# A change to a kernel

A Trainium2 kernel in raw Bass. Each change is traced through the code before it is run; then its result is given, and at the end why.

## The inputs

The reference program's inputs, by name, type and shape:

~~~text
L0_attn_h: float32 [4, 1024, 128]
L0_attn_ln_w: float32 [2, 128]
L0_attn_ln_b: float32 [2, 128]
L0_attn_Wk: float32 [2, 128, 128]
L0_attn_Wv: float32 [2, 128, 128]
L0_attn_Wr: float32 [2, 128, 128]
L0_attn_Wo: float32 [2, 128, 128]
L0_ffn_router_w: float32 [128, 8]
L0_ffn_router_b: float32 [8]
L0_ffn_w_c_fc: float32 [8, 128, 512]
L0_ffn_b_c_fc: float32 [8, 1, 512]
L0_ffn_w_gate: float32 [8, 128, 512]
L0_ffn_b_gate: float32 [8, 1, 512]
L0_ffn_w_c_proj: float32 [8, 512, 128]
L0_ffn_b_c_proj: float32 [8, 1, 128]
~~~

## The kernel

This version passes the check below. Parts that the changes do not touch are left out, as marked.

~~~python
from contextlib import ExitStack
import numpy as np
import concourse.bass as bass
from concourse import mybir
ALU = mybir.AluOpType
ACT = mybir.ActivationFunctionType
AX = mybir.AxisListType
F32 = mybir.dt.float32
F32R = mybir.dt.float32r
BF16 = mybir.dt.bfloat16
U32 = mybir.dt.uint32
P = 128
B, T, L = 4, 1024, 2
TILES = T // P
HT = TILES // 2
HALF = HT * P
E, K, H = 8, 2, 512
HC = H // P
CAP = int(1.2 * K * T // E)
COLS = CAP + CAP % 2
PART = 104
PARTS = 3
SLOTS = PART * PARTS
GROUPS = -(-E * SLOTS // (4 * P))
ROWS = GROUPS * 4 * P
POINTS = E * HC
FAR = float(1 << 20)
EPS = 1e-5
DECAY = 0.95
assert CAP <= COLS <= SLOTS and L == 2 and K == 2
# ... lines 31 to 58 stand in the diff
TENSOR_ROUTE = {1: [("turn", 4)], 2: [("logits", 0)], 3: [("turn", 5)], 4: [("logits", 1)], 6: [("count", 0)]}
SCALAR_MIX = {9: [("turned", 0)], 10: [("kr", 0)], 11: [("turned", 1)], 12: [("kr", 1)],
              17: [("turned", 2)], 18: [("kr", 2)], 19: [("turned", 3)], 20: [("kr", 3)]}
SCALAR_ROUTE = {1: [("turned", 4)], 3: [("turned", 5)], 5: [("lead", 0)]}
VECTOR_MIX = {5: [("stats", 0), ("stats", 1)], 7: [("norm", 0)], 8: [("norm", 1)], 11: [("mix", 0)], 12: [("mix", 1)],
              13: [("add", 0), ("stats", 2)], 15: [("add", 1), ("stats", 3), ("norm", 2)], 16: [("norm", 3)],
              19: [("mix", 2)], 20: [("mix", 3)], 21: [("add", 2), ("stats", 4)], 23: [("add", 3), ("stats", 5)]}
VECTOR_ROUTE = {0: [("norm", 4), ("norm", 5)], 3: [("top", 0)], 4: [("top", 1), ("choice", 0)], 6: [("rows", 0)]}
VECTOR_COMBINE = {6: [("gather_sum", 0)], 8: [("final_norm", 0)], 10: [("gather_sum", 1)], 13: [("final_norm", 1)]}
POOL_MIX = {6: [("rstd", 0), ("rstd", 1)], 14: [("rstd", 2)], 15: [("rstd", 3)], 17: [("skip_sum", 0)],
            22: [("rstd", 4), ("rstd", 5)]}
POOL_ROUTE = {5: [("shares", 0)], **{10 + j: [("scatter", j)] for j in range(8)}}
POOL_COMBINE = {**{1 + j: [("gather", j)] for j in range(8)}, 7: [("final_rstd", 0), ("gather", 6)],
                11: [("final_rstd", 1)]}
# ... lines 73 to 81 stand in the diff
    return b > 0
def time_mix_moe(nc, h, ln_w, ln_b, Wk, Wv, Wr, Wo, router_w, router_b, w_fc, b_fc, w_gate, b_gate,
                 w_proj, b_proj, out):
    with ExitStack() as ctx:
        def sb(name, shape, dt=F32):
            return ctx.enter_context(nc.sbuf_tensor(name, shape, dt))
        def sem(name):
            return ctx.enter_context(nc.semaphore(name))
        ident = sb("ident", [P, P])
        upto = sb("upto", [P, P], BF16)
        ones = sb("ones", [P, P], BF16)
        decay = sb("decay", [P, HALF])
        power = sb("power", [P, HT])
        expert_id = sb("expert_id", [P, TILES * K * E])
        expert_base = sb("expert_base", [P, TILES * K * E])
        lnw_sb = sb("lnw_sb", [P, L])
        lnb_sb = sb("lnb_sb", [P, L])
        w_mix = sb("w_mix", [P, 4 * L, P])
        router_sb = sb("router_sb", [P, E])
        rbias_sb = sb("rbias_sb", [P, E])
        fc_hi = sb("fc_hi", [P, E, H], F32R)
        fc_lo = sb("fc_lo", [P, E, H], F32R)
        gate_hi = sb("gate_hi", [P, E, H], F32R)
        gate_lo = sb("gate_lo", [P, E, H], F32R)
        proj_sb = sb("proj_sb", [P, E, HC, P])
        bfc_sb = sb("bfc_sb", [P, E, HC])
        bgate_sb = sb("bgate_sb", [P, E, HC])
        bproj_sb = sb("bproj_sb", [P, E, P])
# ... lines 110 to 112 left out
        stats = sb("stats", [P, 2, 3, TILES, 6])
        moments = sb("moments", [P, 2, 3, TILES, 2])
        shifted = sb("shifted", [P, 2, 3, TILES])
        rstd = sb("rstd", [P, 2, 3, TILES])
        normT = sb("normT", [P, T])
        kv_sb = sb("kv_sb", [P, T])
        state = sb("state", [P, T])
        mixed = sb("mixed", [P, T])
# ... lines 121 to 134 left out
        row_from = sb("row_from", [P, RING, TILES * K], U32)
# ... lines 136 to 142 left out
        picked = sb("picked", [P, TILES, K, P])
        w_raw = picked[:, 0:L * 2, :, :].rearrange("p (w l) k d -> p (w l k) d", l=L)
        w_in = prod[:, :, :, :].rearrange("p r c s -> p r (c s)")[:, :, 0:2 * H]
        y_stats = sb("y_stats", [P, TILES, 6])
        y_moments = sb("y_moments", [P, TILES, 2])
        y_shifted = sb("y_shifted", [P, TILES])
        y_rstd = sb("y_rstd", [P, TILES])
# ... lines 150 to 159 stand in the diff
        bproj_in = sem("bproj_in")
        x_loaded = [sem(f"x_loaded{i}") for i in range(2)]
        weights_turned = sem("weights_turned")
# ... lines 163 to 169 left out
        turned_sb = [sem("turned_sb"), sem("turned_sb_last")]
# ... lines 171 to 173 left out
        k_copied = sem("k_copied")
        r_copied = sem("r_copied")
        kv_made = sem("kv_made")
# ... lines 177 to 181 left out
        logits_made = sem("logits_made")
        logits_copied = sem("logits_copied")
# ... lines 184 to 191 left out
        rows_made = sem("rows_made")
# ... lines 193 to 199 left out
        slots_loaded = [sem(f"slots_loaded{g}") for g in range(GROUPS)]
        slots_turned = sem("slots_turned")
        slots_high = sem("slots_high")
        slots_copied = sem("slots_copied")
        weights_high = sem("weights_high")
        weights_split = sem("weights_split")
# ... lines 206 to 228 left out
        def _(sp):
            def load_x(b):
                if b >= 2:
                    sp.wait_ge(normed_made[1], nth(b - 2, 2, 2))
                sp.dma_start(x_in[:, b % 2, :, :], h_view[b]).then_inc(x_loaded[b % 2], 16)
            def load_expert(e):
                if e >= 2:
                    sp.wait_ge(weights_split, e - 1)
                sp.dma_start(w_in[:, e % 2, 0:H], w_gate[e]).then_inc(expert_weights_in[e % 2], 16)
                sp.dma_start(w_in[:, e % 2, H:2 * H], w_fc[e]).then_inc(expert_weights_in[e % 2], 16)
            def load_slots(b, groups):
                for g in groups:
                    if g == 0:
                        sp.wait_ge(scattered, nth(b, 16 * TILES * K, 16 * TILES * K))
                        if later(b):
                            sp.wait_ge(slots_turned, nth(b - 1, GROUPS, GROUPS))
                        else:
                            sp.wait_ge(rows_zeroed, 16 * GROUPS)
                    elif g >= SLOT_RING:
                        sp.wait_ge(slots_turned, nth(b, GROUPS, g - SLOT_RING + 1))
                    sp.dma_start(slot_x[:, g % SLOT_RING, :, :], slot_view[g]).then_inc(slots_loaded[g], 16)
            def store_expert(b, e):
                if e == 0 and later(b):
                    for i in range(2):
                        sp.wait_ge(gathered[i], nth(b - 1, 16 * TILES, 16 * TILES))
                sp.wait_ge(o_copied, nth(b, E, e + 1))
                i = (b * E + e) % OUT_RING
                sp.dma_start(expert_view[e], o_sb[:, i, :, :]).then_inc(o_stored[i], 16)
            def store_out(b):
                for i in range(2):
                    sp.wait_ge(y_normed, nth(b, 2, i + 1))
                    sp.dma_start(out_view[b][:, HT * i:HT * i + HT, :],
                                 picked[:, HT * i:HT * i + HT, 0, :]).then_inc(out_stored, 16)
            def period(b):
                for e in range(E):
                    store_expert(b, e)
                    if e == 1 and b + 3 < B:
# ... lines 266 to 268 left out
                    if e == 4 and b + 1 < B:
                        load_slots(b + 1, range(SLOT_RING))
                if b + 1 < B:
                    load_slots(b + 1, range(SLOT_RING, GROUPS))
            load_x(0)
# ... lines 274 to 287 stand in the diff
            store_out(B - 1)
            sp.wait_ge(out_stored, nth(B, 32, 0))
        @block.tensor
        def _(pe):
# ... lines 292 to 331 stand in the diff
            def out(b, n):
                c = step(b, n)
                pe.wait_ge(mixed_made, c)
# ... lines 335 to 338 left out
                for j in range(HT):
                    mm = nc.tensor.matmul(ps_o[:, P * j:P * j + P],
                                          mixed[:, HALF * (n % 2) + P * j:HALF * (n % 2) + P * j + P],
                                          w_mix[:, 3 * L + n // 2, :], start=True, stop=True)
# ... lines 343 to 367 stand in the diff
                    rest = TILES - 1 - j
                    for k in range(K):
                        nc.tensor.matmul(counts[:, j + 1:TILES, k, :], ones[:, :],
                                         chosen[:, j:j + 1, k, :].to_broadcast([P, rest, E]),
                                         start=False, stop=False, skip_group_check=True)
                for j in range(TILES):
                    mm = nc.tensor.matmul(counts[:, :, 1, :], ones[:, :],
                                          chosen[:, j:j + 1, 0, :].to_broadcast([P, TILES, E]),
                                          start=False, stop=(j == TILES - 1), skip_group_check=True)
                mm.then_inc(counts_made, 1)
            stages = {"turn": turn, "kvr": kvr, "out": out, "logits": logits, "count": count}
# ... lines 379 to 387 stand in the diff
                    if later(b):
                        pe.wait_ge(slots_copied, nth(b - 1, GROUPS, GROUPS))
                elif g >= 3:
                    pe.wait_ge(slots_copied, nth(b, GROUPS, g - 2))
                    if b + 1 < B:
                        if g == 3:
                            pe.wait_ge(turned_sb[1], step(b + 1, 5))
                        else:
                            pe.wait_ge(rows_made, b + 2)
                for j in range(4):
                    mm = nc.tensor.transpose(bank[g % 3][:, P * j:P * j + P], slot_x[:, g % SLOT_RING, j, :], ident[:, :])
                mm.then_inc(slots_turned, 1)
            def hidden_pair(b, e, j):
                c = e * HC + j
                cols = slice(e * SLOTS, e * SLOTS + COLS)
                chunk = slice(P * j, P * j + P)
                if j == 0:
# ... lines 405 to 410 stand in the diff
                    ps = pair[c % 2][which][:, 0:COLS]
                    nc.tensor.matmul(ps, hi[:, e, chunk], slotT_hi[:, cols], start=True, stop=False)
                    nc.tensor.matmul(ps, hi[:, e, chunk], slotT_lo[:, cols], start=False, stop=False)
                    nc.tensor.matmul(ps, lo[:, e, chunk], slotT_hi[:, cols], start=False, stop=True).then_inc(made, 1)
            def project(b, e):
                pe.wait_ge(hidden_made, nth(b, 2 * E, 2 * e + 2))
                if not later(b) and e == 0:
                    pe.wait_ge(proj_in, 16 * E)
                if e or later(b):
                    pe.wait_ge(o_copied, nth(b, E, e))
                pe.wait_ge(x_added, outs[0])
                for i in range(PARTS):
                    for c in range(HC):
                        mm = nc.tensor.matmul(ps_o[0:PART, P * i:P * i + P],
                                              hidden[:, e % 2, c, PART * i:PART * i + PART], proj_sb[:, e, c, :],
                                              start=(c == 0), stop=(c == HC - 1))
                mm.then_inc(o_made, 1)
                projects[0] += 1
            def period(b):
                for point in range(POINTS):
# ... lines 431 to 434 left out
                    if b + 1 < B:
                        for name, n in TENSOR_ROUTE.get(point, ()):
                            stages[name](b + 1, n)
                    if point in (7, 8):
                        turn_slots(b, point - 4)
                    if b + 2 < B:
                        for name, n in TENSOR_MIX.get(point, ()):
                            stages[name](b + 2, n)
                project(b, E - 1)
                if b + 1 < B:
                    for g in range(3):
                        turn_slots(b + 1, g)
            pe.wait_ge(consts_made, 6)
            pe.wait_ge(mix_weights_in, 16 * 4)
            for i in range(4 * L):
# ... lines 450 to 456 stand in the diff
                turn_slots(0, g)
            for b in range(B):
                period(b)
        @block.scalar
        def _(act):
            def turned(b, n):
# ... lines 463 to 492 stand in the diff
                    act.wait_ge(share_made, nth(b - 1, 1, 1))
                nc.scalar.activation(gap_t[:, :], gap[:, :], ACT.Tanh, scale=0.5).then_inc(gap_turned, 1)
            stages = {"turned": turned, "kr": kr, "lead": lead}
            def copy_slots(b, g):
                act.wait_ge(slots_turned, nth(b, GROUPS, g + 1))
                if later(b):
                    act.wait_ge(h_made, nth(b - 1, POINTS, POINTS))
                nc.scalar.activation(slotT_hi[:, 4 * P * g:4 * P * g + 4 * P], bank[g % 3][:, :], ACT.Copy)\
                  .then_inc(slots_high, 1)
            def high(e, _):
                act.wait_ge(expert_weights_in[e % 2], 32 * (e // 2 + 1))
                nc.scalar.activation(gate_hi[:, e, :], w_in[:, e % 2, 0:H], ACT.Copy)
                nc.scalar.activation(fc_hi[:, e, :], w_in[:, e % 2, H:2 * H], ACT.Copy).then_inc(weights_high, 1)
# ... lines 506 to 511 stand in the diff
                                     bias=bgate_sb[:, e, j:j + 1]).then_inc(g_copied, 1)
            def silu(b, e, i):
                act.wait_ge(prod_made, nth(b, POINTS, e * HC + 2 * i + 2))
                if e >= 2 or later(b):
# ... lines 516 to 518 left out
            stages["high"] = high
            def period(b):
                for point in range(POINTS):
# ... lines 522 to 527 left out
                    if b + 1 < B:
                        for name, n in SCALAR_ROUTE.get(point, ()):
                            stages[name](b + 1, n)
                    if point in (7, 8):
                        copy_slots(b, point - 4)
                    if b + 2 < B:
                        for name, n in SCALAR_MIX.get(point, ()):
                            stages[name](b + 2, n)
                silu(b, E - 1, 1)
                if b + 1 < B:
                    for g in range(3):
                        copy_slots(b + 1, g)
# ... lines 540 to 554 stand in the diff
                                     bank[i][:, :].rearrange("p (w d) -> p w d", w=4), ACT.Copy)\
                  .then_inc(weights_copied, 1)
            for name, b, n in SCALAR_HEAD:
                stages[name](b, n)
            for g in range(3):
                copy_slots(0, g)
            for b in range(B):
                period(b)
        @block.vector
        def _(dve):
            def source_of(b, n):
                return (x_in, x_mid, x_in)[n // 2][:, b % 2, :, :]
            def stats_of(b, n):
                norm, half = divmod(n, 2)
                r, last = b % 2, n // 4
                if n == 0:
                    dve.wait_ge(x_loaded[r], 16 * (b // 2 + 1))
                if norm > 0:
                    dve.wait_ge(x_added, step(b, n - 2))
                if b >= 2:
                    dve.wait_ge(normed_made[last], step(b - 2, n))
                for j in range(HT * half, HT * half + HT):
                    i = nc.vector.bn_stats(stats[:, r, norm, j, :], source_of(b, n)[:, j, :])
                i.then_inc(stats_made[last], 1)
                dve.wait_ge(stats_made[last], step(b, n))
                for j in range(HT * half, HT * half + HT):
                    i = nc.vector.bn_aggr(moments[:, r, norm, j, :], stats[:, r, norm, j, :])
                i.then_inc(moments_made[last], 1)
            def norm_of(b, n):
                norm, half = divmod(n, 2)
                r, last = b % 2, n // 4
                dve.wait_ge(rstd_made[last], step(b, n))
                if not last and step(b, n) > 2:
                    dve.wait_ge(turned_ps[0], step(b, n) - 2)
                if last and b >= RING:
                    dve.wait_ge(y_made, nth(b - RING, 2, 2))
                dve.wait_ge(moments_made[last], step(b, n))
                dst = x_ln[:, b % RING, :, :] if last else normed
                for j in range(HT * half, HT * half + HT):
                    i = nc.vector.tensor_scalar(dst[:, j, :], source_of(b, n)[:, j, :], moments[:, r, norm, j, 0:1],
                                                rstd[:, r, norm, j:j + 1], ALU.subtract, ALU.mult)
                i.then_inc(normed_made[last], 1)
            def mix(b, n):
                lo, hi = HALF * (n % 2), HALF * (n % 2) + HALF
# ... lines 599 to 605 stand in the diff
                nc.vector.tensor_tensor_scan(state[:, lo:hi], decay[:, :], kv_sb[:, lo:hi],
                                             state[:, lo - 1:lo] if n % 2 else 0.0, ALU.mult, ALU.add)\
                  .then_inc(state_made, 1)
                dve.wait_ge(r_copied, c)
                dve.wait_ge(state_made, c)
                nc.vector.scalar_tensor_tensor(mixed[:, lo:hi], mixed[:, lo:hi], 1.0, state[:, lo:hi],
                                               ALU.add, ALU.mult).then_inc(mixed_made, 1)
            def add(b, n):
                layer, half = divmod(n, 2)
                tiles = slice(HT * half, HT * half + HT)
                src = x_in[:, b % 2, tiles, :]
                dve.wait_ge(out_made, step(b, n))
                if layer == 0:
                    if b >= 2:
                        dve.wait_ge(skip_made, b - 1)
                        dve.wait_ge(normed_made[0], step(b - 2, 2 + half))
                    dst = x_mid[:, b % 2, tiles, :]
                else:
                    dve.wait_ge(skip_made, b + 1)
# ... lines 625 to 636 stand in the diff
                nc.vector.tensor_tensor(slotT_lo[:, cols], bank[g % 3][:, :], slotT_hi[:, cols].bitcast(F32),
# ... lines 638 to 649 stand in the diff
                if later(b):
                    dve.wait_ge(gap_made, nth(b - 1, 1, 1))
                for j in tiles:
                    i = nc.vector.max(top_v[:, j, :], logit[:, j, :])
                i.then_inc(top_made, 1)
                dve.wait_ge(top_made, nth(b, 2, half + 1))
                if later(b):
# ... lines 657 to 660 left out
            def choice(b, _):
                dve.wait_ge(top_made, nth(b, 2, 2))
                if later(b):
                    dve.wait_ge(gap_turned, nth(b - 1, 1, 1))
                nc.vector.tensor_tensor(gap[:, :], top_v[:, :, 0:1].rearrange("p j o -> p (j o)"),
                                        top_v[:, :, 1:2].rearrange("p j o -> p (j o)"), ALU.subtract)\
                  .then_inc(gap_made, 1)
                dve.wait_ge(top_index_made, nth(b, 2, 2))
                if later(b):
                    dve.wait_ge(chosen_made, nth(b - 1, 1, 1))
                nc.vector.tensor_copy(top_f[:, :, :], top_i[:, :, 0:K]).then_inc(top_copied, 1)
                dve.wait_ge(top_copied, nth(b, 1, 1))
                dve.wait_ge(consts_made, 6)
                if later(b):
                    dve.wait_ge(rows_made, nth(b - 1, 1, 1))
                nc.vector.tensor_tensor(
                    chosen[:, :, :, :].rearrange("p j k e -> p (j k) e"),
                    expert_id[:, :].rearrange("p (c e) -> p c e", e=E),
# ... lines 679 to 685 stand in the diff
                nc.vector.scalar_tensor_tensor(row_in[:, :], counts, float(CAP), expert_base[:, :],
                                               ALU.min, ALU.add).then_inc(rows_step, 1)
                nc.vector.tensor_scalar(row_far[:, :], counts, float(CAP), FAR, ALU.is_gt, ALU.mult)\
                  .then_inc(rows_step, 1)
                dve.wait_ge(rows_step, nth(b, 5, 2))
                nc.vector.tensor_tensor(row_both[:, 0, :, :], row_in[:, :].rearrange("p (c e) -> p c e", e=E),
                                        picks, ALU.mult).then_inc(rows_step, 1)
                nc.vector.tensor_tensor(row_far[:, :], row_far[:, :], row_in[:, :], ALU.add).then_inc(rows_step, 1)
                dve.wait_ge(rows_step, nth(b, 5, 4))
                nc.vector.tensor_tensor(row_both[:, 1, :, :], row_far[:, :].rearrange("p (c e) -> p c e", e=E),
                                        picks, ALU.mult).then_inc(rows_step, 1)
                dve.wait_ge(rows_step, nth(b, 5, 5))
                nc.vector.tensor_reduce(row_f[:, :, :].rearrange("p w c -> p (w c)"),
                                        row_both[:, :, :, :].rearrange("p w c e -> p (w c) e"), AX.X, ALU.add)\
# ... lines 700 to 703 left out
                        dve.wait_ge(gathered[i], nth(b - RING, 16 * TILES, 16 * TILES))
                if later(b):
                    dve.wait_ge(scattered, nth(b - 1, 16 * TILES * K, 16 * TILES * K))
# ... lines 707 to 713 stand in the diff
                for j in range(HT * half, HT * half + HT):
                    i = nc.vector.scalar_tensor_tensor(picked[:, j, 0, :], picked[:, j, 0, :], share[:, b % RING, j, 0:1],
                                                       x_ln[:, b % RING, j, :], ALU.mult, ALU.add)
                i.then_inc(part_made, 1)
                dve.wait_ge(part_made, nth(b, 2, half + 1))
                for j in range(HT * half, HT * half + HT):
                    i = nc.vector.scalar_tensor_tensor(picked[:, j, 1, :], picked[:, j, 1, :], share[:, b % RING, j, 1:2],
                                                       picked[:, j, 0, :], ALU.mult, ALU.add)
                i.then_inc(y_made, 1)
                dve.wait_ge(y_made, nth(b, 2, half + 1))
                for j in range(HT * half, HT * half + HT):
                    i = nc.vector.bn_stats(y_stats[:, j, :], picked[:, j, 1, :])
                i.then_inc(y_stats_made, 1)
                dve.wait_ge(y_stats_made, nth(b, 2, half + 1))
                for j in range(HT * half, HT * half + HT):
                    i = nc.vector.bn_aggr(y_moments[:, j, :], y_stats[:, j, :])
                i.then_inc(y_moments_made, 1)
            def final_norm(b, half):
                dve.wait_ge(y_rstd_made, nth(b, 2, half + 1))
                dve.wait_ge(y_moments_made, nth(b, 2, half + 1))
                for j in range(HT * half, HT * half + HT):
                    i = nc.vector.tensor_scalar(picked[:, j, 0, :], picked[:, j, 1, :], y_moments[:, j, 0:1],
                                                y_rstd[:, j:j + 1], ALU.subtract, ALU.mult)
                i.then_inc(y_normed, 1)
            combine_stages = {"gather_sum": gather_sum, "final_norm": final_norm}
            def product(b, e, j):
# ... lines 740 to 745 stand in the diff
                                               gate_s[:, c % 2, :], ALU.add, ALU.mult).then_inc(prod_made, 1)
            def copy_out(b, e):
                dve.wait_ge(o_made, nth(b, E, e + 1))
                dve.wait_ge(bproj_in, 16)
# ... lines 750 to 752 left out
                nc.vector.tensor_tensor(o_sb[:, c % OUT_RING, :, :],
                                        ps_o[0:PART, 0:PARTS * P].rearrange("p (i d) -> p i d", d=P),
                                        bproj_sb[0:PART, e:e + 1, :].to_broadcast([PART, PARTS, P]), ALU.add)\
                  .then_inc(o_copied, 1)
            def period(b):
                for point in range(POINTS):
                    e, j = divmod(point, HC)
                    if b < B:
# ... lines 761 to 779 left out
            nc.vector.memset(decay[:, :], DECAY).then_inc(vector_consts, 1)
# ... lines 781 to 789 left out
        def _(pool):
            def rstd_of(b, n):
                norm, half = divmod(n, 2)
                r, last = b % 2, n // 4
                tiles = slice(HT * half, HT * half + HT)
                pool.wait_ge(moments_made[last], step(b, n))
                nc.gpsimd.tensor_scalar(shifted[:, r, norm, tiles],
                                        moments[:, r, norm, tiles, 1:2].rearrange("p j o -> p (j o)"),
                                        EPS, None, ALU.add).then_inc(shifted_made[last], 1)
                pool.wait_ge(shifted_made[last], step(b, n))
                nc.gpsimd.tensor_tensor(rstd[:, r, norm, tiles], shifted[:, r, norm, tiles], power[:, :], ALU.pow)\
                  .then_inc(rstd_made[last], 1)
            def skip_sum(b, _):
                pool.wait_ge(x_added, step(b, 1))
                nc.gpsimd.tensor_tensor(x_in[:, b % 2, :, :], x_in[:, b % 2, :, :], x_mid[:, b % 2, :, :], ALU.add)\
                  .then_inc(skip_made, 1)
            def shares(b, _):
# ... lines 807 to 809 left out
                nc.gpsimd.tensor_scalar(share[:, b % RING, :, 0:1].rearrange("p j o -> p (j o)"), gap_t[:, :], 0.5, 0.5,
                                        ALU.mult, ALU.add)
                nc.gpsimd.tensor_scalar(share[:, b % RING, :, 1:2].rearrange("p j o -> p (j o)"), gap_t[:, :], -0.5, 0.5,
                                        ALU.mult, ALU.add).then_inc(share_made, 1)
            def scatter(b, j):
                if j == 0:
                    pool.wait_ge(rows_made, nth(b, 1, 1))
                    pool.wait_ge(normed_made[1], step(b, 5))
                    if later(b):
                        for g in range(GROUPS):
                            pool.wait_ge(slots_loaded[g], nth(b - 1, 16, 16))
                    else:
                        pool.wait_ge(rows_zeroed, 16 * GROUPS)
                for k in range(K):
                    c = j * K + k
                    nc.gpsimd.indirect_dma_start(
# ... lines 826 to 832 stand in the diff
                    for i in range(OUT_RING):
                        pool.wait_ge(o_stored[i], 16 * stored(b, i))
                    if later(b):
# ... lines 836 to 841 stand in the diff
                        out=picked[:, j, k, :], out_offset=None, in_=expert_rows,
                        in_offset=bass.IndirectOffsetOnAxis(ap=row_from[:, b % RING, c:c + 1], axis=0),
                        bounds_check=E * SLOTS - 1, oob_is_err=False).then_inc(gathered[half], 16)
            def final_rstd(b, half):
                tiles = slice(HT * half, HT * half + HT)
                pool.wait_ge(y_moments_made, nth(b, 2, half + 1))
                if later(b):
                    pool.wait_ge(y_normed, nth(b - 1, 2, 2))
                nc.gpsimd.tensor_scalar(y_shifted[:, tiles],
                                        y_moments[:, tiles, 1:2].rearrange("p j o -> p (j o)"),
                                        EPS, None, ALU.add).then_inc(y_shifted_made, 1)
# ... lines 853 to 868 left out
            nc.gpsimd.memset(ident[:, :], 0.0).then_inc(pool_consts, 1)
            nc.gpsimd.memset(ones[:, :], 1.0).then_inc(consts_made, 1)
            nc.gpsimd.memset(power[:, :], -0.5).then_inc(consts_made, 1)
            nc.gpsimd.memset(upto[:, :], 1.0).then_inc(pool_consts, 1)
# ... lines 873 to 902 left out
~~~

## The check

Each version is built for the chip and then run in the instruction-level simulator with its race detector on. The run must end, and the outputs must be finite and agree with the reference within bounds. A version can fail by a data race, a semaphore race, a deadlock, NaN or inf, wrong values, a read of memory that it has not written, or a refusal by the build. The simulator fills memory that was never written with NaN and refuses most reads of bytes that still belong to an earlier tile.

## Change 1, to the kernel above

~~~diff
--- before.py
+++ after.py
@@ -31,28 +31,29 @@
 RING = 3
 OUT_RING = 3
 SLOT_RING = 3
-MIX_ORDER = [(b, n) for layer in range(L) for b in range(2) for n in (2 * layer, 2 * layer + 1)] + \
-            [(b, n) for b in range(2, B) for n in range(4)]
-TENSOR_HEAD = [("turn", 0, 0), ("kvr", 0, 0), ("turn", 0, 1), ("kvr", 0, 1), ("turn", 1, 0), ("kvr", 1, 0), ("out", 0, 0),
-               ("turn", 1, 1), ("kvr", 1, 1), ("out", 0, 1), ("turn", 0, 2), ("kvr", 0, 2), ("out", 1, 0),
-               ("turn", 0, 3), ("kvr", 0, 3), ("out", 1, 1), ("turn", 1, 2), ("kvr", 1, 2), ("out", 0, 2),
-               ("turn", 1, 3), ("kvr", 1, 3), ("out", 0, 3), ("turn", 0, 4), ("logits", 0, 0), ("out", 1, 2),
-               ("turn", 0, 5), ("logits", 0, 1), ("out", 1, 3), ("count", 0, 0)]
-SCALAR_HEAD = [("turned", 0, 0), ("kr", 0, 0), ("turned", 0, 1), ("kr", 0, 1), ("turned", 1, 0), ("kr", 1, 0),
-               ("turned", 1, 1), ("kr", 1, 1), ("turned", 0, 2), ("kr", 0, 2), ("turned", 0, 3), ("kr", 0, 3),
-               ("turned", 1, 2), ("kr", 1, 2), ("turned", 1, 3), ("kr", 1, 3), ("turned", 0, 4), ("turned", 0, 5),
-               ("lead", 0, 0)] + [("high", e, 0) for e in range(8)]
-VECTOR_HEAD = [("stats", 0, 0), ("stats", 0, 1), ("norm", 0, 0), ("norm", 0, 1), ("stats", 1, 0), ("stats", 1, 1),
-               ("norm", 1, 0), ("mix", 0, 0), ("norm", 1, 1), ("mix", 0, 1), ("add", 0, 0), ("stats", 0, 2),
-               ("mix", 1, 0), ("norm", 0, 2), ("add", 0, 1), ("stats", 0, 3), ("mix", 1, 1), ("norm", 0, 3),
-               ("add", 1, 0), ("stats", 1, 2), ("mix", 0, 2), ("norm", 1, 2), ("add", 1, 1), ("stats", 1, 3),
-               ("mix", 0, 3), ("norm", 1, 3), ("add", 0, 2), ("stats", 0, 4), ("mix", 1, 2), ("norm", 0, 4),
-               ("add", 0, 3), ("stats", 0, 5), ("mix", 1, 3), ("norm", 0, 5), ("top", 0, 0), ("add", 1, 2),
-               ("stats", 1, 4), ("top", 0, 1), ("choice", 0, 0), ("add", 1, 3), ("stats", 1, 5), ("rows", 0, 0)] + \
-              [("low", e, 0) for e in range(8)]
-POOL_HEAD = [("rstd", 0, 0), ("rstd", 0, 1), ("rstd", 1, 0), ("rstd", 1, 1), ("rstd", 0, 2), ("rstd", 0, 3),
-             ("skip_sum", 0, 0), ("rstd", 1, 2), ("rstd", 1, 3), ("rstd", 0, 4), ("skip_sum", 1, 0), ("rstd", 0, 5),
-             ("shares", 0, 0)] + [("scatter", 0, j) for j in range(8)] + [("rstd", 1, 4), ("rstd", 1, 5)]
+TENSOR_HEAD = [("turn", 0, 0), ("kvr", 0, 0), ("turn", 0, 1), ("kvr", 0, 1), ("out", 0, 0), ("turn", 0, 2),
+               ("out", 0, 1), ("kvr", 0, 2), ("turn", 0, 3), ("kvr", 0, 3), ("turn", 1, 0), ("kvr", 1, 0),
+               ("out", 0, 2), ("out", 0, 3), ("turn", 1, 1), ("turn", 0, 4), ("kvr", 1, 1), ("turn", 0, 5),
+               ("logits", 0, 0), ("logits", 0, 1), ("out", 1, 0), ("count", 0, 0), ("out", 1, 1), ("turn", 1, 2),
+               ("kvr", 1, 2), ("turn", 1, 3), ("kvr", 1, 3), ("out", 1, 2), ("out", 1, 3)]
+SCALAR_HEAD = [("turned", 0, 0), ("kr", 0, 0), ("turned", 0, 1), ("kr", 0, 1), ("high", 0, 0), ("high", 1, 0),
+               ("turned", 0, 2), ("kr", 0, 2), ("turned", 0, 3), ("kr", 0, 3), ("high", 2, 0), ("turned", 1, 0),
+               ("kr", 1, 0), ("high", 3, 0), ("turned", 1, 1), ("turned", 0, 4), ("kr", 1, 1), ("turned", 0, 5),
+               ("high", 4, 0), ("lead", 0, 0), ("high", 5, 0), ("high", 6, 0), ("turned", 1, 2), ("kr", 1, 2),
+               ("high", 7, 0), ("turned", 1, 3), ("kr", 1, 3)]
+VECTOR_HEAD = [("stats", 0, 0), ("stats", 0, 1), ("norm", 0, 0), ("norm", 0, 1),
+               ("mix", 0, 0), ("mix", 0, 1), ("add", 0, 0), ("stats", 0, 2), ("add", 0, 1), ("norm", 0, 2),
+               ("stats", 0, 3), ("norm", 0, 3), ("stats", 1, 0), ("stats", 1, 1), ("norm", 1, 0), ("norm", 1, 1), ("mix", 0, 2), ("mix", 0, 3), ("add", 0, 2),
+               ("stats", 0, 4), ("mix", 1, 0), ("add", 0, 3), ("norm", 0, 4), ("stats", 0, 5), ("mix", 1, 1),
+               ("norm", 0, 5), ("top", 0, 0), ("top", 0, 1), ("choice", 0, 0), ("add", 1, 0), ("stats", 1, 2),
+               ("rows", 0, 0), ("add", 1, 1), ("stats", 1, 3), ("norm", 1, 2), ("norm", 1, 3), ("mix", 1, 2),
+               ("mix", 1, 3), ("add", 1, 2), ("stats", 1, 4), ("add", 1, 3), ("stats", 1, 5)]
+POOL_HEAD = [("rstd", 0, 0), ("rstd", 0, 1), ("low", 0, 0), ("low", 1, 0),
+             ("rstd", 0, 2), ("rstd", 0, 3), ("rstd", 1, 0), ("rstd", 1, 1), ("skip_sum", 0, 0), ("low", 2, 0), ("rstd", 0, 4), ("low", 3, 0),
+             ("rstd", 0, 5), ("low", 4, 0), ("shares", 0, 0), ("low", 5, 0), ("rstd", 1, 2), ("rstd", 1, 3),
+             ("scatter", 0, 0), ("scatter", 0, 1), ("low", 6, 0), ("low", 7, 0), ("skip_sum", 1, 0), ("scatter", 0, 2),
+             ("scatter", 0, 3), ("scatter", 0, 4), ("scatter", 0, 5), ("scatter", 0, 6), ("scatter", 0, 7),
+             ("rstd", 1, 4), ("rstd", 1, 5)]
 TENSOR_MIX = {9: [("turn", 0)], 10: [("kvr", 0)], 11: [("turn", 1)], 12: [("kvr", 1)], 13: [("out", 0)],
               15: [("out", 1)], 17: [("turn", 2)], 18: [("kvr", 2)], 19: [("turn", 3)], 20: [("kvr", 3)],
               21: [("out", 2)], 23: [("out", 3)]}
@@ -73,9 +74,11 @@
 def nth(b, per, k):
     return b * per + k
 def step(b, n):
-    return MIX_ORDER.index((b, n)) + 1 if n < 4 else nth(b, 2, n - 3)
+    return nth(b, 4, n + 1) if n < 4 else nth(b, 2, n - 3)
 def mixed_by(b):
-    return 4 * max(b + 1, 2)
+    return 4 * (max(b, 1) + 1)
+def banks_between(b):
+    return 2 if b < 2 else 1
 def stored(b, i):
     return len([c for c in range(E * (b + 1)) if c % OUT_RING == i])
 def later(b):
@@ -150,10 +153,19 @@
         pair = [[ctx.enter_context(nc.psum_tensor(f"pair{i}{n}", [P, 512], F32)) for n in "gh"] for i in range(2)]
         ps_o = ctx.enter_context(nc.psum_tensor("ps_o", [P, 512], F32))
         bank = [ctx.enter_context(nc.psum_tensor(f"bank{i}", [P, 512], F32)) for i in range(3)]
+        def mix_banks(b, n):
+            if banks_between(b) == 2 and n % 2:
+                return pair[0][0], pair[0][1], pair[1][0]
+            return bank
+        def route_banks(b):
+            return (pair[1][1],) * 3 if b == 0 else bank
+        def route_turned(b):
+            return picked[:, HT:TILES, :, :].rearrange("p j k d -> p (j k d)") if b == 0 else normT
         slot_rows = nc.dram_tensor("slot_rows", [ROWS, P], F32, kind="Internal").ap()
         expert_rows = nc.dram_tensor("expert_rows", [E * SLOTS, P], F32, kind="Internal").ap()
         consts_made = sem("consts_made")
         mix_weights_in = sem("mix_weights_in")
+        ln_in = sem("ln_in")
         small_in = sem("small_in")
         expert_weights_in = [sem(f"expert_weights_in{i}") for i in range(2)]
         proj_in = sem("proj_in")
@@ -274,14 +286,23 @@
             load_x(1)
             load_expert(0)
             load_expert(1)
+            sp.dma_start(router_sb[:, :], router_w).then_inc(small_in, 16)
+            sp.dma_start(rbias_sb[:, :], router_b.partition_broadcast(P)).then_inc(small_in, 16)
             sp.wait_ge(zeroed, 1)
             for g in range(GROUPS):
                 sp.dma_start(slot_view[g], slot_x[:, 0, :, :]).then_inc(rows_zeroed, 16)
+            load_expert(2)
+            load_expert(3)
+            with nc.allow_non_contiguous_dma("per-feature columns"):
+                sp.dma_start(bfc_sb[:, :, :], b_fc.rearrange("e a (c p) -> p e (a c)", p=P)).then_inc(small_in, 16)
+                sp.dma_start(bgate_sb[:, :, :], b_gate.rearrange("e a (c p) -> p e (a c)", p=P)).then_inc(small_in, 16)
+            for e in range(4, E):
+                load_expert(e)
+            sp.dma_start(bproj_sb[:, :, :], b_proj.rearrange("e a d -> (e a d)").partition_broadcast(P))\
+              .then_inc(bproj_in, 16)
             for e in range(E):
                 sp.dma_start(proj_sb[:, e, :, :], w_proj[e].rearrange("(c p) d -> p c d", p=P)).then_inc(proj_in, 16)
             load_x(2)
-            for e in range(2, E):
-                load_expert(e)
             load_slots(0, range(GROUPS))
             for b in range(B):
                 period(b)
@@ -292,40 +313,43 @@
             def turn(b, n):
                 last = n // 4
                 pe.wait_ge(normed_made[last], step(b, n))
-                if not last and step(b, n) > 1:
-                    pe.wait_ge(r_copied, step(b, n) - 1)
+                between = banks_between(b)
+                if not last and step(b, n) > between:
+                    pe.wait_ge(r_copied, step(b, n) - between)
                 if n == 0 and b >= 2:
                     pe.wait_ge(turned_sb[1], step(b - 1, 5))
                     pe.wait_ge(slots_copied, nth(b - 2, GROUPS, 4))
-                if n == 4:
+                if n == 4 and later(b):
                     pe.wait_ge(r_copied, mixed_by(b))
-                    if later(b):
-                        pe.wait_ge(slots_copied, nth(b - 1, GROUPS, 1))
+                    pe.wait_ge(slots_copied, nth(b - 1, GROUPS, 1))
                 if n == 5:
                     pe.wait_ge(turned_sb[1], step(b, 4))
                 source = x_ln[:, b % RING, :, :] if last else normed
+                ps = (route_banks(b) if last else mix_banks(b, n))[0]
                 for j in range(HT):
-                    mm = nc.tensor.transpose(bank[0][:, P * j:P * j + P], source[:, HT * (n % 2) + j, :], ident[:, :])
+                    mm = nc.tensor.transpose(ps[:, P * j:P * j + P], source[:, HT * (n % 2) + j, :], ident[:, :])
                 mm.then_inc(turned_ps[last], 1)
             def kvr(b, n):
                 half = slice(HALF * (n % 2), HALF * (n % 2) + HALF)
                 layer = n // 2
                 c = step(b, n)
+                between = banks_between(b)
+                ps_r, ps_k, ps_v = mix_banks(b, n)
                 pe.wait_ge(turned_sb[0], c)
-                if c > 1:
-                    pe.wait_ge(k_copied, c - 1)
+                if c > between:
+                    pe.wait_ge(k_copied, c - between)
                 if n == 0 and b >= 2:
                     pe.wait_ge(rows_made, b)
                     pe.wait_ge(slots_copied, nth(b - 2, GROUPS, 5))
-                nc.tensor.matmul(bank[1][:, :], w_mix[:, layer, :], normT[:, half], start=True, stop=True)\
+                nc.tensor.matmul(ps_k[:, :], w_mix[:, layer, :], normT[:, half], start=True, stop=True)\
                   .then_inc(k_made, 1)
-                if c > 1:
-                    pe.wait_ge(kv_made, c - 1)
+                if c > between:
+                    pe.wait_ge(kv_made, c - between)
                 if n == 0 and b >= 2:
                     pe.wait_ge(logits_copied, nth(b - 1, 2, 2))
-                nc.tensor.matmul(bank[2][:, :], w_mix[:, L + layer, :], normT[:, half], start=True, stop=True)\
+                nc.tensor.matmul(ps_v[:, :], w_mix[:, L + layer, :], normT[:, half], start=True, stop=True)\
                   .then_inc(v_made, 1)
-                nc.tensor.matmul(bank[0][:, :], w_mix[:, 2 * L + layer, :], normT[:, half], start=True, stop=True)\
+                nc.tensor.matmul(ps_r[:, :], w_mix[:, 2 * L + layer, :], normT[:, half], start=True, stop=True)\
                   .then_inc(r_made, 1)
             outs = [0]
             projects = [0]
@@ -343,25 +367,29 @@
                 mm.then_inc(out_made, 1)
                 outs[0] += 1
             def logits(b, half):
+                pe.wait_ge(small_in, 16 * 4)
                 pe.wait_ge(turned_sb[1], step(b, 4 + half))
-                if half == 0:
+                if not later(b):
+                    pe.wait_ge(turned_sb[1], step(b, 5))
+                elif half == 0:
                     pe.wait_ge(kv_made, mixed_by(b))
-                    if later(b):
-                        pe.wait_ge(slots_copied, nth(b - 1, GROUPS, 3))
+                    pe.wait_ge(slots_copied, nth(b - 1, GROUPS, 3))
                 else:
                     pe.wait_ge(logits_copied, nth(b, 2, 1))
                 for j in range(HT):
-                    mm = nc.tensor.matmul(bank[2][:, E * j:E * j + E],
-                                          normT[:, HALF * half + P * j:HALF * half + P * j + P],
+                    t = HT * half + j
+                    mm = nc.tensor.matmul(route_banks(b)[2][:, E * t:E * t + E], route_turned(b)[:, P * t:P * t + P],
                                           router_sb[:, :], start=True, stop=True)
                 mm.then_inc(logits_made, 1)
             def count(b, _):
                 pe.wait_ge(chosen_made, nth(b, 1, 1))
-                pe.wait_ge(k_copied, mixed_by(b))
-                if later(b):
+                if later(b):
+                    pe.wait_ge(k_copied, mixed_by(b))
                     pe.wait_ge(slots_copied, nth(b - 1, GROUPS, 2))
-                counts = bank[1][:, 0:TILES * K * E].rearrange("p (j k e) -> p j k e", k=K, e=E)
-                nc.tensor.matmul(bank[1][:, 0:TILES * K * E], upto[:, :],
+                else:
+                    pe.wait_ge(logits_copied, nth(b, 2, 2))
+                counts = route_banks(b)[1][:, 0:TILES * K * E].rearrange("p (j k e) -> p j k e", k=K, e=E)
+                nc.tensor.matmul(route_banks(b)[1][:, 0:TILES * K * E], upto[:, :],
                                  chosen[:, :, :, :].rearrange("p j k e -> p (j k e)"),
                                  start=True, stop=False, skip_group_check=True)
                 for j in range(TILES - 1):
@@ -379,9 +407,9 @@
             def turn_slots(b, g):
                 pe.wait_ge(slots_loaded[g], nth(b, 16, 16))
                 if g == 0:
-                    pe.wait_ge(r_copied, min(mixed_by(b + 1), 4 * B) if later(b) else mixed_by(b))
-                    pe.wait_ge(k_copied, min(mixed_by(b + 1), 4 * B) if later(b) else mixed_by(b))
-                    pe.wait_ge(kv_made, min(mixed_by(b + 1), 4 * B) if later(b) else mixed_by(b))
+                    pe.wait_ge(r_copied, min(mixed_by(b + 1), 4 * B) if later(b) else mixed_by(0))
+                    pe.wait_ge(k_copied, min(mixed_by(b + 1), 4 * B) if later(b) else mixed_by(0))
+                    pe.wait_ge(kv_made, min(mixed_by(b + 1), 4 * B) if later(b) else mixed_by(0))
                     pe.wait_ge(turned_sb[1], step(b, 5))
                     pe.wait_ge(rows_made, b + 1)
                     pe.wait_ge(logits_copied, nth(b, 2, 2))
@@ -405,6 +433,10 @@
                     pe.wait_ge(slots_copied, nth(b, GROUPS, (e * SLOTS + COLS - 1) // (4 * P) + 1))
                     if not later(b):
                         pe.wait_ge(weights_split, e + 1)
+                if c == 0 and not later(b):
+                    for read in (r_copied, k_copied, kv_made):
+                        pe.wait_ge(read, nth(1, 4, 4))
+                    pe.wait_ge(rows_made, 1)
                 if c >= 2 or later(b):
                     pe.wait_ge(prod_made, nth(b, POINTS, c - 1))
                 for which, (hi, lo, made) in enumerate(((gate_hi, gate_lo, g_made), (fc_hi, fc_lo, h_made))):
@@ -450,7 +482,6 @@
                 mm = nc.tensor.transpose(bank[i // 4][:, P * (i % 4):P * (i % 4) + P], w_raw[:, i, :], ident[:, :])
             mm.then_inc(weights_turned, 1)
             pe.wait_ge(weights_copied, 2)
-            pe.wait_ge(small_in, 16 * 6)
             for name, b, n in TENSOR_HEAD:
                 stages[name](b, n)
             for g in range(3):
@@ -463,30 +494,32 @@
                 half = n % 2
                 last = n // 4
                 act.wait_ge(turned_ps[last], step(b, n))
-                if last:
+                if last and later(b):
                     act.wait_ge(r_made, mixed_by(b) - 1 + half)
-                elif step(b, n) > 2:
+                elif not last and step(b, n) > 2:
                     act.wait_ge(r_made, step(b, n) - 2)
                 if n < 2 and b >= 2:
                     act.wait_ge(logits_made, nth(b - 1, 2, half + 1))
-                dst = normT[:, HALF * half:HALF * half + HALF]
+                if last and not later(b):
+                    act.wait_ge(weights_turned, 1)
+                tokens = slice(HALF * half, HALF * half + HALF)
                 if not last:
-                    nc.scalar.activation(dst, bank[0][:, :], ACT.Identity, bias=lnb_sb[:, n // 2:n // 2 + 1],
+                    nc.scalar.activation(normT[:, tokens], mix_banks(b, n)[0][:, :], ACT.Identity, bias=lnb_sb[:, n // 2:n // 2 + 1],
                                          scale=lnw_sb[:, n // 2:n // 2 + 1]).then_inc(turned_sb[0], 1)
                 else:
-                    nc.scalar.activation(dst, bank[0][:, :], ACT.Copy).then_inc(turned_sb[1], 1)
+                    nc.scalar.activation(route_turned(b)[:, tokens], route_banks(b)[0][:, :], ACT.Copy).then_inc(turned_sb[1], 1)
             def kr(b, n):
                 half = slice(HALF * (n % 2), HALF * (n % 2) + HALF)
                 c = step(b, n)
                 act.wait_ge(k_made, c)
                 if c > 2:
                     act.wait_ge(state_made, c - 2)
-                nc.scalar.activation(kv_sb[:, half], bank[1][:, :], ACT.Copy, scale=(1.0 - DECAY) / 2)\
+                nc.scalar.activation(kv_sb[:, half], mix_banks(b, n)[1][:, :], ACT.Copy, scale=(1.0 - DECAY) / 2)\
                   .then_inc(k_copied, 1)
                 act.wait_ge(r_made, c)
                 if c > 2:
                     act.wait_ge(out_made, c - 2)
-                nc.scalar.activation(mixed[:, half], bank[0][:, :], ACT.Tanh, scale=0.5).then_inc(r_copied, 1)
+                nc.scalar.activation(mixed[:, half], mix_banks(b, n)[0][:, :], ACT.Tanh, scale=0.5).then_inc(r_copied, 1)
             def lead(b, _):
                 act.wait_ge(gap_made, nth(b, 1, 1))
                 if later(b):
@@ -506,6 +539,8 @@
             def gate_copy(b, e, j):
                 c = e * HC + j
                 act.wait_ge(g_made, nth(b, POINTS, c + 1))
+                if c == 0 and not later(b):
+                    act.wait_ge(small_in, 16 * 4)
                 if c >= 2 or later(b):
                     act.wait_ge(prod_made, nth(b, POINTS, c - 1))
                 nc.scalar.activation(gate_s[:, c % 2, :], pair[c % 2][0][:, 0:COLS], ACT.Identity,
@@ -540,15 +575,9 @@
             for i, w in enumerate((Wk, Wv, Wr, Wo)):
                 act.dma_start(w_raw[:, L * i:L * i + L, :], w.rearrange("l e d -> e l d")).then_inc(mix_weights_in, 16)
             with nc.allow_non_contiguous_dma("per-feature columns"):
-                act.dma_start(lnw_sb[:, :], ln_w.rearrange("l d -> d l")).then_inc(small_in, 16)
-                act.dma_start(lnb_sb[:, :], ln_b.rearrange("l d -> d l")).then_inc(small_in, 16)
-                act.dma_start(bfc_sb[:, :, :], b_fc.rearrange("e a (c p) -> p e (a c)", p=P)).then_inc(small_in, 16)
-                act.dma_start(bgate_sb[:, :, :], b_gate.rearrange("e a (c p) -> p e (a c)", p=P)).then_inc(small_in, 16)
-            act.dma_start(router_sb[:, :], router_w).then_inc(small_in, 16)
-            act.dma_start(rbias_sb[:, :], router_b.partition_broadcast(P)).then_inc(small_in, 16)
-            act.dma_start(bproj_sb[:, :, :], b_proj.rearrange("e a d -> (e a d)").partition_broadcast(P))\
-               .then_inc(bproj_in, 16)
-            act.wait_ge(small_in, 16 * 6)
+                act.dma_start(lnw_sb[:, :], ln_w.rearrange("l d -> d l")).then_inc(ln_in, 16)
+                act.dma_start(lnb_sb[:, :], ln_b.rearrange("l d -> d l")).then_inc(ln_in, 16)
+            act.wait_ge(ln_in, 32)
             act.wait_ge(weights_turned, 1)
             for i in range(2):
                 nc.scalar.activation(w_mix[:, 4 * i:4 * i + 4, :],
@@ -599,7 +628,7 @@
                 c = step(b, n)
                 dve.wait_ge(k_copied, c)
                 dve.wait_ge(v_made, c)
-                nc.vector.tensor_tensor(kv_sb[:, lo:hi], bank[2][:, :], kv_sb[:, lo:hi], ALU.mult).then_inc(kv_made, 1)
+                nc.vector.tensor_tensor(kv_sb[:, lo:hi], mix_banks(b, n)[2][:, :], kv_sb[:, lo:hi], ALU.mult).then_inc(kv_made, 1)
                 dve.wait_ge(kv_made, c)
                 if c > 1:
                     dve.wait_ge(mixed_made, c - 1)
@@ -625,12 +654,6 @@
                     dst = src
                 nc.vector.tensor_tensor(dst, src, ps_o[:, :].rearrange("p (j d) -> p j d", d=P), ALU.add)\
                   .then_inc(x_added, 1)
-            def low(e, _):
-                dve.wait_ge(weights_high, e + 1)
-                nc.vector.tensor_tensor(gate_lo[:, e, :], w_in[:, e % 2, 0:H], gate_hi[:, e, :].bitcast(F32),
-                                        ALU.subtract)
-                nc.vector.tensor_tensor(fc_lo[:, e, :], w_in[:, e % 2, H:2 * H], fc_hi[:, e, :].bitcast(F32),
-                                        ALU.subtract).then_inc(weights_split, 1)
             def slots_low(b, g):
                 cols = slice(4 * P * g, 4 * P * g + 4 * P)
                 dve.wait_ge(slots_high, nth(b, GROUPS, g + 1))
@@ -638,12 +661,13 @@
                                         ALU.subtract).then_inc(slots_copied, 1)
             def top(b, half):
                 tiles = range(HT * half, HT * half + HT)
-                dve.wait_ge(small_in, 16 * 6)
-                dve.wait_ge(logits_made, nth(b, 2, half + 1))
+                dve.wait_ge(small_in, 16 * 4)
+                dve.wait_ge(logits_made, nth(b, 2, half + 1 if later(b) else 2))
                 if later(b):
                     dve.wait_ge(top_index_made, nth(b - 1, 2, half + 1))
                 nc.vector.tensor_tensor(logit[:, HT * half:HT * half + HT, :],
-                                        bank[2][:, 0:HT * E].rearrange("p (j e) -> p j e", e=E),
+                                        route_banks(b)[2][:, HT * E * half:HT * E * half + HT * E]
+                                        .rearrange("p (j e) -> p j e", e=E),
                                         rbias_sb[:, :].rearrange("p (o e) -> p o e", o=1).to_broadcast([P, HT, E]),
                                         ALU.add).then_inc(logits_copied, 1)
                 dve.wait_ge(logits_copied, nth(b, 2, half + 1))
@@ -679,7 +703,7 @@
                     top_f[:, :, :].rearrange("p j (k o) -> p (j k) o", o=1).to_broadcast([P, TILES * K, E]),
                     ALU.is_equal).then_inc(chosen_made, 1)
             def rows(b, _):
-                counts = bank[1][:, 0:TILES * K * E]
+                counts = route_banks(b)[1][:, 0:TILES * K * E]
                 picks = chosen[:, :, :, :].rearrange("p j k e -> p (j k) e")
                 dve.wait_ge(counts_made, nth(b, 1, 1))
                 dve.wait_ge(chosen_made, nth(b, 1, 1))
@@ -707,7 +731,7 @@
                 nc.vector.tensor_copy(row_from[:, b % RING, :], row_f[:, 0, :])
                 nc.vector.tensor_copy(row_to[:, :], row_f[:, 1, :]).then_inc(rows_made, 1)
             stages = {"stats": stats_of, "norm": norm_of, "mix": mix, "add": add, "top": top,
-                      "choice": choice, "rows": rows, "low": low}
+                      "choice": choice, "rows": rows}
             def gather_sum(b, half):
                 dve.wait_ge(gathered[half], nth(b, 16 * TILES, 16 * TILES))
                 dve.wait_ge(share_made, nth(b, 1, 1))
@@ -740,6 +764,8 @@
                 c = e * HC + j
                 dve.wait_ge(h_made, nth(b, POINTS, c + 1))
                 dve.wait_ge(g_copied, nth(b, POINTS, c + 1))
+                if c == 0 and not later(b):
+                    dve.wait_ge(weights_split, E)
                 if j == 0 and (e >= 2 or later(b)):
                     dve.wait_ge(hidden_made, nth(b, 2 * E, 2 * e - 2))
                 nc.vector.scalar_tensor_tensor(prod[:, e % 2, j, :], pair[c % 2][1][:, 0:COLS], bfc_sb[:, e, j:j + 1],
@@ -826,7 +852,13 @@
                         out=slot_rows, out_offset=bass.IndirectOffsetOnAxis(ap=row_to[:, c:c + 1], axis=0),
                         in_=x_ln[:, b % RING, j, :], in_offset=None, bounds_check=ROWS - 1, oob_is_err=False)\
                       .then_inc(scattered, 16)
-            stages = {"rstd": rstd_of, "skip_sum": skip_sum, "shares": shares, "scatter": scatter}
+            def low(e, _):
+                pool.wait_ge(weights_high, e + 1)
+                nc.gpsimd.tensor_tensor(gate_lo[:, e, :], w_in[:, e % 2, 0:H], gate_hi[:, e, :].bitcast(F32),
+                                        ALU.subtract)
+                nc.gpsimd.tensor_tensor(fc_lo[:, e, :], w_in[:, e % 2, H:2 * H], fc_hi[:, e, :].bitcast(F32),
+                                        ALU.subtract).then_inc(weights_split, 1)
+            stages = {"low": low, "rstd": rstd_of, "skip_sum": skip_sum, "shares": shares, "scatter": scatter}
             def gather(b, j):
                 half = j // HT
                 if j == 0:
@@ -836,6 +868,7 @@
                         pool.wait_ge(out_stored, nth(b - 1, 32, 32))
                     else:
                         pool.wait_ge(weights_turned, 1)
+                        pool.wait_ge(logits_made, 2)
                 for k in range(K):
                     c = j * K + k
                     nc.gpsimd.indirect_dma_start(
~~~

### Trace

**Step 1. Hunks in order.**
- Head tables: `MIX_ORDER` removed. The four heads are reordered, `high` is interleaved in `SCALAR_HEAD`, and `low` moves from `VECTOR_HEAD` to `POOL_HEAD`.
- `step` becomes `nth(b, 4, n + 1)` for n < 4; `mixed_by` is rewritten; `banks_between` is new.
- `mix_banks`, `route_banks`, `route_turned`: odd halves of batches 0 and 1 go to `pair[0][0], pair[0][1], pair[1][0]`. Batch 0's routing goes to `pair[1][1]` and to `picked[:, HT:TILES]`. New semaphore `ln_in`.
- SP: router and bias loads move there, with expert loads spread among them; `small_in` now counts four DMAs.
- PE `turn`, `kvr`, `logits`, `count`, `turn_slots`, `hidden_pair`: new banks and waits.
- ACT `turned`, `kr`, `gate_copy`, and the preamble with `ln_in`.
- DVE `mix`, `top`, `rows`, `product`: new banks and waits; `low` removed.
- Pool: `low` added; `gather` also waits `logits_made`.

**Step 2. Do the semaphore numbers follow the queue order?** `step(0, n)` is 1..4 and `step(1, n)` is 5..8. In `TENSOR_HEAD` the kvr entries run (0,0) (0,1) (0,2) (0,3) (1,0) (1,1) (1,2) (1,3), and the turn and out entries with n < 4 keep that order. `norm`, `mix` and `add` in `VECTOR_HEAD` do too, as does `rstd` in `POOL_HEAD`. The last-layer entries (n of 4 and 5) count on index 1 of the paired semaphores. The numbering agrees.

**Step 3. `mixed_by`.** Old values for b = 0..3 are 8, 8, 12, 16. New: 4·(max(b,1)+1) gives 8, 8, 12, 16. No change in value.

**Step 4. Bank reuse at two-step distance.** `kvr(0,2)` is c = 3 on `bank`. Its last user is c = 1, and `pe.wait_ge(k_copied, c - between)` waits for 1; `kv_made` and, in `turn`, `r_copied` do likewise. At c = 4 the pair banks were last used at c = 2. At c = 9 (batch 2) `between` is 1, so every wait is for 8, covering both parities. `hidden_pair` at c == 0 waits `nth(1, 4, 4)` = 8 on all three read semaphores, and `rows_made` 1 for `pair[1][1]`. Those lines close the PSUM ownership question, including bank collisions.

**Step 5. Batch 0 routing in one bank.** `turn(0,5)` waits `turned_sb[1]` 1. `logits(0, ·)` waits `turned_sb[1]` 2, so both transposes have been read. `top` waits `logits_made` 2 and `count` waits `logits_copied` 2. Accesses alternate without overlap. `route_turned(0)` is 4·2·128 = 1024 columns, equal to T, in tiles 4..7; `w_raw` occupies tiles 0..3. `gather` waits `logits_made` 2 before overwriting. No race there.

**Step 6. Small weights.** `small_in` receives router, router bias, bfc and bgate: 4·16 = 64, matching `16 * 4` in `logits`, `top` and `gate_copy`. The bfc load follows `load_expert(3)`, which waits `weights_split` 2, that is `low(1)`; Pool reaches it after `rstd(0,1)`. `ln_in` gets 32 before ACT reads the norm weights. Every first read has a writer.

**Step 7. `low` on Pool.** All operands are SBUF tensors, so the Trainium skill's PSUM prohibition for GPSIMD is not touched. `load_expert(e)` waits `weights_split` e − 1, and `product` waits `E` before `prod` overwrites the aliased `w_in`. Two same-engine subtractions share one increment on the second. Each Q7 core works through its own 16 partitions in order, so this holds.

**Step 8. Do the reordered heads form a cycle?** Walk the first entries by hand.

PE: `turn(0,0)`, `kvr(0,0)`, `turn(0,1)`, `kvr(0,1)`, `out(0,0)`, `turn(0,2)`, `out(0,1)`, `kvr(0,2)`.

DVE: `stats`, `stats`, `norm(0,0)`, `norm(0,1)`, `mix(0,0)`, `mix(0,1)`, `add(0,0)`, `stats(0,2)`, `add(0,1)`, `norm(0,2)`.

The first trips run. `norm(0,0)` and `norm(0,1)` bring `normed_made[0]` to 2; the two kvr entries and the ACT copies follow; `mix` brings `mixed_made` to 2. PE `out(0,0)` sets `out_made` to 1. DVE `add(0,0)` waits `out_made` 1 and passes, setting `x_added` to 1. `stats(0,2)` waits `x_added` `step(0,0)` = 1 and passes.

DVE then stands at `add(0,1)`: `dve.wait_ge(out_made, step(b, n))` with step(0,1) = 2. Only `mm.then_inc(out_made, 1)` in `out` raises it, and the second such increment is `out(0,1)`.

PE stands one entry before that, at `turn(0,2)`: `pe.wait_ge(normed_made[last], step(b, n))` with last = 0 and step(0,2) = 3. The third increment of `normed_made[0]` is `i.then_inc(normed_made[last], 1)` in `norm(0,2)`, which DVE lists after `add(0,1)`.

**Step 9. Can either wait be met another way?** `normed_made[0]` is 2 after `norm(0,0)` and `norm(0,1)`; no other printed place increments it. `out_made` is raised only in `out`. The left-out lines 335 to 338 stand inside `out`, so they cannot make `out(0,1)` run before `turn(0,2)`. Could PE overtake? The skill gives PE a reorder window only for pulling LDWEIGHTS ahead; matmuls stay in program order, and a sequencer wait in front holds what follows. DVE is strict FIFO. The kernel is raw Bass with its order fixed by `for name, b, n in TENSOR_HEAD`. Neither side can move.

**Step 10. The old order, for contrast.** The old `TENSOR_HEAD` had `out(0,1)` before `turn(0,2)`, while the old DVE head had `norm(0,2)` before `add(0,1)`. The new lists reverse both, and each reversal alone would run: `turn(0,2)` first needs `norm(0,2)` first. Together they cross.

**Step 11. What else stops.** ACT runs `high(0)` and `high(1)`, then waits in `turned(0,2)` for `turned_ps[0]` 3. Pool finishes `low(0)`, `low(1)` and `rstd(0,2)`, then waits in `rstd(0,3)` for statistics that DVE never makes. SP loads experts 2 and 3, then waits at `load_expert(4)` for `weights_split` 3. All engines are halted.

**Step 12. Weighing.** The bank split, the aliases and the semaphore counts checked all hold. The crossing of `turn(0,2)`/`out(0,1)` on PE with `add(0,1)`/`norm(0,2)` on DVE does not depend on timing, and is met in the first batch before any output is stored. No earlier race was found. The forecast is a deadlock.

Verdict before the run: it deadlocks (chance of passing: 2 in 100).

### Result

The version deadlocked.

~~~text
DeadlockException: Deadlock detected!
simulate(): machine quiescent with 18 timeline(s) still parked — deadlock:
  core 0 I-2336: parked on SemWait { wait: SyncWait { sync_type: semaphore, id: 122, ant_name: Some("turned_ps"), wait_mode: sem_ge_imm, wait_value: Some(3), wait_reg: None }, receive_overhead_ns: 4 }
  core 0 I-259: parked on SemWait { wait: SyncWait { sync_type: semaphore, id: 120, ant_name: Some("normed_made"), wait_mode: sem_ge_imm, wait_value: Some(3), wait_reg: None }, receive_overhead_ns: 12 }
  core 0 I-3210: parked on SemWait { wait: SyncWait { sync_type: semaphore, id: 134, ant_name: Some("out_made"), wait_mode: sem_ge_imm, wait_value: Some(2), wait_reg: None }, receive_overhead_ns: 7 }
  core 0 I-4798: parked on SemWait { wait: SyncWait { sync_type: semaphore, id: 114, ant_name: Some("moments_made"), wait_mode: sem_ge_imm, wait_value: Some(4), wait_reg: None }, receive_overhead_ns: 35 }
[cut]
~~~

## Trying a fix

Steps 8 and 9 found this crossing. I-259, `normed_made` 3, is PE at `turn(0,2)`; I-3210, `out_made` 2, is DVE at `add(0,1)`. `turned_ps` 3 and `moments_made` 4 follow from it. Restoring `out(0,1)` before `turn(0,2)` suffices; the message is cut.

~~~diff
--- before.py
+++ after.py
@@ -32,6 +32,6 @@
 OUT_RING = 3
 SLOT_RING = 3
-TENSOR_HEAD = [("turn", 0, 0), ("kvr", 0, 0), ("turn", 0, 1), ("kvr", 0, 1), ("out", 0, 0), ("turn", 0, 2),
-               ("out", 0, 1), ("kvr", 0, 2), ("turn", 0, 3), ("kvr", 0, 3), ("turn", 1, 0), ("kvr", 1, 0),
+TENSOR_HEAD = [("turn", 0, 0), ("kvr", 0, 0), ("turn", 0, 1), ("kvr", 0, 1), ("out", 0, 0), ("out", 0, 1),
+               ("turn", 0, 2), ("kvr", 0, 2), ("turn", 0, 3), ("kvr", 0, 3), ("turn", 1, 0), ("kvr", 1, 0),
                ("out", 0, 2), ("out", 0, 3), ("turn", 1, 1), ("turn", 0, 4), ("kvr", 1, 1), ("turn", 0, 5),
                ("logits", 0, 0), ("logits", 0, 1), ("out", 1, 0), ("count", 0, 0), ("out", 1, 1), ("turn", 1, 2),
~~~

`out(0,1)` needs `mixed_made` 2 and likely `x_added` 1, both reached before `add(0,1)`, so `norm(0,2)` can follow and release `turn(0,2)`. A walk of the remaining heads, with `high`, `low` and the expert loads, finds no other crossing. Each queue keeps its order of steps, so the counts hold. The remaining risk is a race hidden by the early halt, perhaps from `low` on Pool or from left-out lines. Chance of passing: 85 in 100.

The patched version passed the check.

The pass confirms that restoring the PE order alone is enough to break the cycle, and that no second fault lay behind it in the simulator; the patched version was not run on a chip. The patch cures the fault and adds no wait. It gives up `turn(0,2)` ahead of `out(0,1)`, one part of the new order. The code shows another place: `norm(0,2)` ahead of `add(0,1)` in `VECTOR_HEAD` (not run). The forecast's wait on `x_added` rests on left-out lines.

## Why change 1 failed

The rule comes from the code: each list is walked in order and a wait holds what follows it. Before the change PE had `out(0,1)` before `turn(0,2)`, and DVE had `norm(0,2)` before `add(0,1)`, so nothing crossed. The Trainium skill's page on TensorE keeps matmuls in program order, and VectorE is strict FIFO, so a chip would hang too (not run).

The trace in hindsight. Step 8 decided it by walking the PE and DVE lists together up to the two waits, and step 9 closed other sources of both increments. Step 11's predictions for ACT and Pool also hold. Step 9 met left-out lines in `out`, but rested only on their place inside that function. Step 10's claim that each reversal alone would run is shown for the DVE order by the patched version; for the PE order alone it is not run. The patched version keeps the bank split, aliases and counts of steps 4 to 7, so its pass bears those steps out for the simulator only.

To carry over. When per-engine stage lists are reordered by hand, walk the engines' lists together and, for each wait, find the stage that makes its last needed increment; check that this stage does not stand behind a wait that only the waiting engine's later entries can meet, directly or through other engines.
